# Moving the token-shift mix products from GpSimd to ScalarE, a tensor operand for the LayerNorm epsilon, and the matching start-up counts

A Trainium2 kernel in raw Bass, reviewed for correctness before it was run.

## The reference

~~~python
import numpy as np
import jax
import jax.numpy as jnp
def _softmax(x, axis=-1):
    return jax.nn.softmax(x, axis=axis)
def _gelu(x):
    return jax.nn.gelu(x, approximate=True)
def _silu(x):
    return jax.nn.silu(x)
def _sigmoid(x):
    return jax.nn.sigmoid(x)
def _layernorm(x, axis=-1, eps=1e-05):
    m = jnp.mean(x, axis=axis, keepdims=True)
    v = jnp.var(x, axis=axis, keepdims=True)
    return (x - m) / jnp.sqrt(v + eps)
def _scatter_add(tgt, idx, src, axis=0):
    return tgt.at[idx].add(src)
def _segment_sum(src, seg, n):
    return jax.ops.segment_sum(src, seg, n)
kernel_name = 'mk_seq_postln_d2_jaxref_r4_4da8d8'
def setup_inputs(seed: int=0):
    np.random.seed(seed)
    _w = jnp.asarray
    def _L0_attn_setup():
        import jax, jax.numpy as jnp
        import numpy as np
        B, T, D = (4, 512, 256)
        H, DK = (8, 64)
        EPS = 1e-06
        def _xavier(key, shape):
            fan_in, fan_out = (shape[1], shape[0])
            lim = float(np.sqrt(6.0 / (fan_in + fan_out)))
            return jax.random.uniform(key, shape, jnp.float32, -lim, lim)
        def _phi(u):
            return jax.nn.elu(u) + 1.0
        key = jax.random.key(seed)
        ks = jax.random.split(key, 7)
        x = jax.random.normal(ks[0], (B, T, D), jnp.float32)
        W_Q = _xavier(ks[1], (H * DK, D))
        W_K = _xavier(ks[2], (H * DK, D))
        W_V = _xavier(ks[3], (H * DK, D))
        W_g_w = _xavier(ks[4], (H * DK, D))
        W_g_b = jax.random.normal(ks[5], (H * DK,), jnp.float32) * 0.02
        W_O = _xavier(ks[6], (D, H * DK))
        decay_log = jnp.zeros((H,), jnp.float32)
        return {'x': x, 'W_Q': W_Q, 'W_K': W_K, 'W_V': W_V, 'W_g_w': W_g_w, 'W_g_b': W_g_b, 'W_O': W_O, 'decay_log': decay_log}
    _L0_attn_in = _L0_attn_setup()
    def _L0_ffn_setup():
        import jax, jax.numpy as jnp
        import numpy as np
        DIM = 256
        def _reference_tuple_inner(x, W_r, W_k, W_v, mu_r, mu_k):
            B, T, C = x.shape
            x_prev = jnp.concatenate([jnp.zeros((B, 1, C), x.dtype), x[:, :-1, :]], axis=1)
            xr = mu_r * x + (1.0 - mu_r) * x_prev
            xk = mu_k * x + (1.0 - mu_k) * x_prev
            r = jax.nn.sigmoid(jnp.einsum('btc,dc->btd', xr, W_r))
            k = jnp.einsum('btc,dc->btd', xk, W_k)
            k_act = jnp.square(jax.nn.relu(k))
            out = r * jnp.einsum('btc,dc->btd', k_act, W_v)
            new_state = x[:, -1, :]
            return (out, new_state)
        key = jax.random.key(seed)
        ks = jax.random.split(key, 6)
        B, T, C = (8, 512, DIM)
        x = jax.random.normal(ks[0], (B, T, C), dtype=jnp.float32)
        s = 1.0 / np.sqrt(C)
        W_r = jax.random.uniform(ks[1], (C, C), jnp.float32, -s, s)
        W_k = jax.random.uniform(ks[2], (C, C), jnp.float32, -s, s)
        W_v = jax.random.uniform(ks[3], (C, C), jnp.float32, -s, s)
        mu_r = jax.random.uniform(ks[4], (C,), jnp.float32)
        mu_k = jax.random.uniform(ks[5], (C,), jnp.float32)
        return {'x': x, 'W_r': W_r, 'W_k': W_k, 'W_v': W_v, 'mu_r': mu_r, 'mu_k': mu_k}
    _L0_ffn_in = _L0_ffn_setup()
    def _L1_attn_setup():
        import jax, jax.numpy as jnp
        import numpy as np
        HIDDEN = 256
        NUM_HEADS = 16
        NUM_KV = 4
        HEAD_DIM = HIDDEN // NUM_HEADS
        GROUPS = NUM_HEADS // NUM_KV
        SCALE = HEAD_DIM ** 0.5
        key = jax.random.key(seed)
        ks = jax.random.split(key, 9)
        s = 0.02
        B, N = (4, 512)
        return {'x': jax.random.normal(ks[0], (B, N, HIDDEN), dtype=jnp.float32), 'Wq': jax.random.normal(ks[1], (HIDDEN, NUM_HEADS * HEAD_DIM), dtype=jnp.float32) * s, 'bq': jnp.zeros((NUM_HEADS * HEAD_DIM,), dtype=jnp.float32), 'Wk': jax.random.normal(ks[2], (HIDDEN, NUM_KV * HEAD_DIM), dtype=jnp.float32) * s, 'bk': jnp.zeros((NUM_KV * HEAD_DIM,), dtype=jnp.float32), 'Wv': jax.random.normal(ks[3], (HIDDEN, NUM_KV * HEAD_DIM), dtype=jnp.float32) * s, 'bv': jnp.zeros((NUM_KV * HEAD_DIM,), dtype=jnp.float32), 'Wo': jax.random.normal(ks[4], (NUM_HEADS * HEAD_DIM, HIDDEN), dtype=jnp.float32) * s, 'bo': jnp.zeros((HIDDEN,), dtype=jnp.float32)}
    _L1_attn_in = _L1_attn_setup()
    def _L1_ffn_setup():
        import jax, jax.numpy as jnp
        import numpy as np
        B, S, D_MODEL, D_FF = (4, 512, 256, 1024)
        def _quantum_transform(hidden, theta, w_real, w_imag):
            imag = w_imag * jnp.sin(theta + hidden * 0.1)
            quantum_phase = jnp.cos(theta) * w_real + jnp.sin(theta) * w_imag
            return hidden + quantum_phase * imag * 0.1
        key = jax.random.key(seed)
        ks = jax.random.split(key, 8)
        return {'x': jax.random.normal(ks[0], (B, S, D_MODEL), dtype=jnp.float32), 'W1': jax.random.normal(ks[1], (D_MODEL, D_FF), dtype=jnp.float32) * (1.0 / np.sqrt(D_MODEL)), 'b1': jnp.zeros((D_FF,), dtype=jnp.float32), 'quantum_phases': jax.random.normal(ks[2], (D_FF,), dtype=jnp.float32) * (2.0 * np.pi), 'quantum_weights_real': jax.random.normal(ks[3], (D_FF,), dtype=jnp.float32) * 0.1, 'quantum_weights_imag': jax.random.normal(ks[4], (D_FF,), dtype=jnp.float32) * 0.1, 'W2': jax.random.normal(ks[5], (D_FF, D_MODEL), dtype=jnp.float32) * (1.0 / np.sqrt(D_FF)), 'b2': jnp.zeros((D_MODEL,), dtype=jnp.float32)}
    _L1_ffn_in = _L1_ffn_setup()
    _d = {'L0_attn_x': _L0_attn_in['x'], 'L0_attn_W_Q': _L0_attn_in['W_Q'], 'L0_attn_W_K': _L0_attn_in['W_K'], 'L0_attn_W_V': _L0_attn_in['W_V'], 'L0_attn_W_g_w': _L0_attn_in['W_g_w'], 'L0_attn_W_g_b': _L0_attn_in['W_g_b'], 'L0_attn_W_O': _L0_attn_in['W_O'], 'L0_attn_decay_log': _L0_attn_in['decay_log'], 'L0_ffn_W_r': _L0_ffn_in['W_r'], 'L0_ffn_W_k': _L0_ffn_in['W_k'], 'L0_ffn_W_v': _L0_ffn_in['W_v'], 'L0_ffn_mu_r': _L0_ffn_in['mu_r'], 'L0_ffn_mu_k': _L0_ffn_in['mu_k'], 'L1_attn_Wq': _L1_attn_in['Wq'], 'L1_attn_bq': _L1_attn_in['bq'], 'L1_attn_Wk': _L1_attn_in['Wk'], 'L1_attn_bk': _L1_attn_in['bk'], 'L1_attn_Wv': _L1_attn_in['Wv'], 'L1_attn_bv': _L1_attn_in['bv'], 'L1_attn_Wo': _L1_attn_in['Wo'], 'L1_attn_bo': _L1_attn_in['bo'], 'L1_ffn_W1': _L1_ffn_in['W1'], 'L1_ffn_b1': _L1_ffn_in['b1'], 'L1_ffn_quantum_phases': _L1_ffn_in['quantum_phases'], 'L1_ffn_quantum_weights_real': _L1_ffn_in['quantum_weights_real'], 'L1_ffn_quantum_weights_imag': _L1_ffn_in['quantum_weights_imag'], 'L1_ffn_W2': _L1_ffn_in['W2'], 'L1_ffn_b2': _L1_ffn_in['b2']}
    _x0 = _d['L0_attn_x']
    _d['L0_attn_x'] = jax.random.normal(jax.random.fold_in(jax.random.key(seed), 1), (16, 1024, 256), dtype=_x0.dtype)
    del _x0
    return _d
def reference(L0_attn_x, L0_attn_W_Q, L0_attn_W_K, L0_attn_W_V, L0_attn_W_g_w, L0_attn_W_g_b, L0_attn_W_O, L0_attn_decay_log, L0_ffn_W_r, L0_ffn_W_k, L0_ffn_W_v, L0_ffn_mu_r, L0_ffn_mu_k, L1_attn_Wq, L1_attn_bq, L1_attn_Wk, L1_attn_bk, L1_attn_Wv, L1_attn_bv, L1_attn_Wo, L1_attn_bo, L1_ffn_W1, L1_ffn_b1, L1_ffn_quantum_phases, L1_ffn_quantum_weights_real, L1_ffn_quantum_weights_imag, L1_ffn_W2, L1_ffn_b2):
    def _L0_attn_ref(x, W_Q, W_K, W_V, W_g_w, W_g_b, W_O, decay_log):
        import jax, jax.numpy as jnp
        import numpy as np
        B, T, D = (4, 512, 256)
        H, DK = (8, 64)
        EPS = 1e-06
        def _xavier(key, shape):
            fan_in, fan_out = (shape[1], shape[0])
            lim = float(np.sqrt(6.0 / (fan_in + fan_out)))
            return jax.random.uniform(key, shape, jnp.float32, -lim, lim)
        def _phi(u):
            return jax.nn.elu(u) + 1.0
        b, t, d = x.shape
        q = _phi((x @ W_Q.T).reshape(b, t, H, DK))
        k = _phi((x @ W_K.T).reshape(b, t, H, DK))
        v = (x @ W_V.T).reshape(b, t, H, DK)
        gamma = jax.nn.sigmoid(decay_log)
        g4 = gamma[None, :, None, None]
        g3 = gamma[None, :, None]
        qT = jnp.moveaxis(q, 1, 0)
        kT = jnp.moveaxis(k, 1, 0)
        vT = jnp.moveaxis(v, 1, 0)
        S0 = jnp.zeros((b, H, DK, DK), x.dtype)
        z0 = jnp.zeros((b, H, DK), x.dtype)
        def step(carry, inp):
            S, z = carry
            qt, kt, vt = inp
            S = g4 * S + jnp.einsum('bhi,bhj->bhij', kt, vt)
            z = g3 * z + kt
            num = jnp.einsum('bhij,bhi->bhj', S, qt)
            den = jnp.sum(z * qt, axis=-1, keepdims=True) + EPS
            return ((S, z), num / den)
        _, ys = jax.lax.scan(step, (S0, z0), (qT, kT, vT))
        outputs = jnp.moveaxis(ys, 0, 1)
        gate = jax.nn.sigmoid(x @ W_g_w.T + W_g_b).reshape(b, t, H, DK)
        y = (outputs * gate).reshape(b, t, H * DK)
        return y @ W_O.T
    def _L0_ffn_ref(x, W_r, W_k, W_v, mu_r, mu_k):
        import jax, jax.numpy as jnp
        import numpy as np
        DIM = 256
        def _reference_tuple_inner(x, W_r, W_k, W_v, mu_r, mu_k):
            B, T, C = x.shape
            x_prev = jnp.concatenate([jnp.zeros((B, 1, C), x.dtype), x[:, :-1, :]], axis=1)
            xr = mu_r * x + (1.0 - mu_r) * x_prev
            xk = mu_k * x + (1.0 - mu_k) * x_prev
            r = jax.nn.sigmoid(jnp.einsum('btc,dc->btd', xr, W_r))
            k = jnp.einsum('btc,dc->btd', xk, W_k)
            k_act = jnp.square(jax.nn.relu(k))
            out = r * jnp.einsum('btc,dc->btd', k_act, W_v)
            new_state = x[:, -1, :]
            return (out, new_state)
        return _reference_tuple_inner(x, W_r, W_k, W_v, mu_r, mu_k)[0]
    def _L1_attn_ref(x, Wq, bq, Wk, bk, Wv, bv, Wo, bo):
        import jax, jax.numpy as jnp
        import numpy as np
        HIDDEN = 256
        NUM_HEADS = 16
        NUM_KV = 4
        HEAD_DIM = HIDDEN // NUM_HEADS
        GROUPS = NUM_HEADS // NUM_KV
        SCALE = HEAD_DIM ** 0.5
        B, N, _ = x.shape
        q = x @ Wq + bq
        k = x @ Wk + bk
        v = x @ Wv + bv
        q = q.reshape(B, N, NUM_HEADS, HEAD_DIM).transpose(0, 2, 1, 3)
        q = q.reshape(B, NUM_KV, GROUPS, N, HEAD_DIM).transpose(0, 2, 1, 3, 4)
        k = k.reshape(B, N, NUM_KV, HEAD_DIM).transpose(0, 2, 1, 3)
        v = v.reshape(B, N, NUM_KV, HEAD_DIM).transpose(0, 2, 1, 3)
        scores = jnp.einsum('bghnd,bhsd->bghns', q, k)
        attn = jax.nn.softmax(scores / SCALE, axis=-1)
        out = jnp.einsum('bghns,bhsd->bghnd', attn, v)
        out = out.transpose(0, 3, 1, 2, 4).reshape(B, N, NUM_HEADS * HEAD_DIM)
        return out @ Wo + bo
    def _L1_ffn_ref(x, W1, b1, quantum_phases, quantum_weights_real, quantum_weights_imag, W2, b2):
        import jax, jax.numpy as jnp
        import numpy as np
        B, S, D_MODEL, D_FF = (4, 512, 256, 1024)
        def _quantum_transform(hidden, theta, w_real, w_imag):
            imag = w_imag * jnp.sin(theta + hidden * 0.1)
            quantum_phase = jnp.cos(theta) * w_real + jnp.sin(theta) * w_imag
            return hidden + quantum_phase * imag * 0.1
        hidden = jnp.einsum('bsd,df->bsf', x, W1) + b1
        q = _quantum_transform(hidden, quantum_phases, quantum_weights_real, quantum_weights_imag)
        act = jax.nn.relu(q)
        return jnp.einsum('bsf,fd->bsd', act, W2) + b2
    x = L0_attn_x
    x = _layernorm(x + _L0_attn_ref(x, L0_attn_W_Q, L0_attn_W_K, L0_attn_W_V, L0_attn_W_g_w, L0_attn_W_g_b, L0_attn_W_O, L0_attn_decay_log), axis=-1)
    x = _layernorm(x + _L0_ffn_ref(x, L0_ffn_W_r, L0_ffn_W_k, L0_ffn_W_v, L0_ffn_mu_r, L0_ffn_mu_k), axis=-1)
    x = _layernorm(x + _L1_attn_ref(x, L1_attn_Wq, L1_attn_bq, L1_attn_Wk, L1_attn_bk, L1_attn_Wv, L1_attn_bv, L1_attn_Wo, L1_attn_bo), axis=-1)
    x = _layernorm(x + _L1_ffn_ref(x, L1_ffn_W1, L1_ffn_b1, L1_ffn_quantum_phases, L1_ffn_quantum_weights_real, L1_ffn_quantum_weights_imag, L1_ffn_W2, L1_ffn_b2), axis=-1)
    return x
_drawn_inputs = setup_inputs
def setup_inputs(seed=0):
    import zlib
    import numpy as np
    out = dict(_drawn_inputs(seed))
    spreads = {'L0_attn_decay_log': (0.0, 0.8),
     'L1_attn_bq': (0.0, 0.8),
     'L1_attn_bk': (0.0, 2.0),
     'L1_attn_bv': (0.0, 0.286),
     'L1_attn_bo': (0.0, 0.1),
     'L1_ffn_b1': (0.0, 0.1),
     'L1_ffn_b2': (0.0, 0.1)}
    factors = {'L0_attn_W_Q': 6.817,
     'L0_attn_W_K': 3.438,
     'L0_attn_W_g_b': 8.0,
     'L0_ffn_W_r': 3.137,
     'L0_ffn_mu_r': 6.476,
     'L1_attn_Wq': 8.0,
     'L1_attn_Wk': 8.0,
     'L1_attn_Wv': 8.0,
     'L1_ffn_quantum_phases': 8.0,
     'L1_ffn_quantum_weights_real': 35.694,
     'L1_ffn_quantum_weights_imag': 8.0}
    for name, (base, spread) in spreads.items():
        noise = np.random.default_rng([zlib.crc32(name.encode()), seed]).standard_normal(out[name].shape)
        drawn = base * np.exp(spread * noise) if base else spread * noise
        out[name] = jnp.asarray(drawn.astype(out[name].dtype))
    for name, factor in factors.items():
        out[name] = (out[name] * factor).astype(out[name].dtype)
    return out
~~~

## The kernel before

This version passed the check below.

Parts that the change does not touch are left out, as marked.

~~~python
from contextlib import ExitStack
import numpy as np
import concourse.bass as bass
from concourse import mybir
F32 = mybir.dt.float32
BF16 = mybir.dt.bfloat16
ACT = mybir.ActivationFunctionType
ALU = mybir.AluOpType
AX = mybir.AxisListType
P = 128
T = 1024
D = 256
KD = D // P
HALF = 512
TT = HALF // P
NT = T // P
H0, DK = 8, 64
NP0 = H0 * DK // P
WIN = DK + 1
KV, GR, HD = 4, 4, 16
NF = 1024 // P
KSTACK = 99
LN_EPS = 1e-5
DEN_EPS = 1e-6
MAGIC = 12582912.0
TWO_PI = 6.283185307179586
TURN = 6.2831850
PI_A, PI_B = 6.28125, 0.0019350051879882812
PI_C = TWO_PI - PI_A - PI_B
# ... lines 30 to 130 left out
RING = ("xt", "g", "v", "q", "k", "kn", "yt", "w", "x1", "kf", "rv", "x2", "pq", "pk", "pv", "wo", "x3", "h", "w2")
# ... lines 132 to 167 left out
def program(nc, A, out):
    NB = A["x"].shape[0]
# ... lines 170 to 172 left out
    with ctx:
        def sb(name, shape, dt=F32):
            return ctx.enter_context(nc.sbuf_tensor(name, shape, dt))
        per = {
            "x_in": 16, "init": 2, "xt": 4, "gz": 8, "gate": 8, "vz": 8,
            "neg": 16, "er": 16, "phi": 16, "qs": 8, "kn": 8, "am": 32, "state": 28, "o_step": 32, "o_div": 16, "y": 16,
            "yt": 8, "ln_step": 64, "ln_stat": 32, "ln_eps": 32, "ln_rstd": 32, "ln_done": 32,
            "x1": 4, "mix_tmp": 8, "mix": 8, "kr": 4, "ka": 4, "sg": 8, "rv_mul": 8,
            "x2": 4, "part1": 6, "rest1": 6, "part2": 6, "parts": 6, "v1": 2, "bo": 2,
            "ks": 16 * 6, "k_out": 16, "q_out": 16, "r_out": 16 * KV, "qs0": 16 * 12, "qs1": 16 * 12, "m0": 16 * 6, "m1": 16 * 6, "mx": 2 * KV * GR * NT, "nm": KV, "mt1": KV, "mt_r": KV, "mt2": KV, "m_parts": KV,
# ... lines 183 to 185 left out
        S = {n: ctx.enter_context(nc.semaphore(n)) for n in per}
        filled = [ctx.enter_context(nc.semaphore(f"filled{b}")) for b in range(8)]
        loads = ctx.enter_context(nc.semaphore("constants_loaded"))
        c_pool = ctx.enter_context(nc.semaphore("c_pool"))
        c_act = ctx.enter_context(nc.semaphore("c_act"))
        c_dve = ctx.enter_context(nc.semaphore("c_dve"))
        START = {"ln_step": per["ln_step"], "out": per["out"]}
# ... lines 193 to 197 left out
        w_q1 = sb("w_q1", [P, KD, D])
        w_vk1 = sb("w_vk1", [P, KD, 2 * KV * HD])
        w_o1 = sb("w_o1", [P, KV, D])
        w_f1 = sb("w_f1", [P, KD, NF * P])
        w_f2 = sb("w_f2", [P, NF, D])
        ident = sb("ident", [P, P])
        decay = sb("decay", [P, H0, P])
        q_pow = sb("q_pow", [P, NP0, P])
        k_pow = sb("k_pow", [P, H0])
        c_pow = sb("c_pow", [P, NP0])
        gate_bias = sb("gate_bias", [P, H0 * DK])
        bo_row = sb("bo_row", [P, D])
        b2_row = sb("b2_row", [P, D])
        bv_row = sb("bv_row", [P, KV * HD])
        cols = sb("cols", [P, 64])
        bq, bk = cols[:, 0:2], cols[0:64, 2:3]
        mu, om = cols[:, 4:8], cols[:, 8:12]
        f_b1, f_turn, f_coef = cols[:, 16:24], cols[:, 24:32], cols[:, 32:40]
        minus_half = cols[:, 40:41]
        lg_pair = cols[:, 44:48]
        lg = cols[:, 48:56]
        x_in = sb("x_in", [P, NT, D])
        xn = sb("xn", [P, NT, D])
        r_a = sb("r_a", [P, KD, T + 1])
        x1T, x3T = r_a, r_a
        r_b = sb("r_b", [P, KD * T])
        x0T = r_b[:, 0:KD * HALF].rearrange("p (k n) -> p k n", k=KD)
        x2T = r_b[:, :].rearrange("p (k n) -> p k n", k=KD)
        O_T, R_T = r_b[:, 0:T], r_b[:, T:2 * T]
        r1 = sb("r1", [P, 8192])
        Qs = r1[:, 0:2048].rearrange("p (a n) -> p a n", a=NP0)
        KT = r1[:, 2048:4096].rearrange("p (a n) -> p a n", a=NP0)
        gate = r1[:, 4096:6144].rearrange("p (t n) -> p t n", t=TT)
        Kn = r1[:, 6144:8192].rearrange("p (c a n) -> p c a n", c=TT, a=NP0)
        probs = r1[:, :].rearrange("p (s n) -> p s n", s=8)
        hidden = r1[:, :].rearrange("p (h f n) -> p h f n", h=2, f=NF)
        r2 = sb("r2", [P, 4096])
# ... lines 235 to 253 left out
        yT = r5[:, :].rearrange("p (s n) -> p s n", s=2)
        m_tmp = r5[:, :].rearrange("p (s n) -> p s n", s=2)
        sig = r5[:, 0:512].rearrange("p (s n) -> p s n", s=2)
        prod = r5[:, 512:1024].rearrange("p (s n) -> p s n", s=2)
# ... lines 258 to 270 left out
        ps = [ctx.enter_context(nc.psum_tensor(f"bank{b}", [P, HALF], F32)) for b in range(4, 8)]
        ps03 = ctx.enter_context(nc.psum_tensor("banks", [P, 4, HALF], F32))
# ... lines 273 to 324 left out
        q_dram = nc.dram_tensor("q_scratch", [3, D, T], BF16).ap()
        k_dram = nc.dram_tensor("k_scratch", [3, KV * HD, T], BF16).ap()
        r_dram = nc.dram_tensor("r_scratch", [GR, T], F32).ap()
# ... lines 328 to 334 left out
        N_LOADS = 30
        N_C_ACT, N_C_DVE = 18, 25
# ... lines 337 to 340 left out
        def _(sp):
            def load(dst, src):
                sp.dma_start(dst, src, allow_slow_non_contiguous=True).then_inc(loads, 16)
            for j, n in enumerate(("wq", "wk", "wv", "wg")):
                load(w_in[:, j], A[n].rearrange("(k p) n -> p k n", p=P))
# ... lines 346 to 366 left out
            load(lg, A["dl"].partition_broadcast(P))
            sp.wait_ge(c_pool, 3)
            for i in range(3):
                load(k_stack[96 + i:97 + i, :, :].rearrange("i k n -> i (k n)").rearrange("i (p n) -> i p n", p=32), m_parts[:, i, :])
# ... lines 371 to 402 left out
                        sp.dma_start(r_dram.rearrange("h (s n) -> (h s) n", n=P), sums[:, 1, :]).then_inc(S["r_out"], 16)
                        sp.wait_ge(S["r_out"], at(b, "r_out", 16 * (g + 1)))
                        if g:
                            sp.wait_ge(S["on"], at(b, "on", g))
                        for h in range(GR):
                            sp.dma_start(R_T[32 * h:32 * h + 32, :], r_dram[h, :].partition_broadcast(32)).then_inc(S["r_in"], 16)
        @block.gpsimd
        def _(pool):
            g = nc.gpsimd
            g.memset(ident[:], 0.0).then_inc(c_pool, 1)
            g.memset(m_parts[:], 1.0).then_inc(c_pool, 1)
            pool.wait_ge(c_pool, 2)
            g.affine_select(out=ident[:], in_=ident[:], compare_op=ALU.not_equal, fill=1.0, base=0,
                            pattern=[[-1, P]], channel_multiplier=1).then_inc(c_pool, 1)
            g.iota(back, pattern=[[1, P]], base=0, channel_multiplier=-1, allow_small_or_imprecise_dtypes=True).then_inc(c_pool, 1)
            g.iota(ahead1, pattern=[[1, P]], base=1, channel_multiplier=0, allow_small_or_imprecise_dtypes=True).then_inc(c_pool, 1)
            g.iota(left, pattern=[[0, 1]], base=P - 1, channel_multiplier=-1, allow_small_or_imprecise_dtypes=True).then_inc(c_pool, 1)
            g.memset(minus_half, -0.5).then_inc(c_pool, 1)
            g.memset(v_aug[:], 1.0).then_inc(c_pool, 1)
            g.memset(state[:], 0.0).then_inc(c_pool, 1)
            g.memset(r_a[:, :, 0:1], 0.0).then_inc(c_pool, 1)
            pool.wait_ge(c_act, 2 + H0)
            g.affine_select(out=decay[:], in_=decay[:], compare_op=ALU.is_ge, fill=0.0, base=0,
                            pattern=[[0, H0], [1, P]], channel_multiplier=-1).then_inc(c_pool, 1)
            pool.wait_ge(c_act, N_C_ACT)
            pool.wait_ge(c_dve, N_C_DVE)
            for name, n in START.items():
                g.sem_inc(S[name], n)
            with pool.Fori(0, NB) as b:
                for key in order:
                    k = key[0]
                    if k == "init":
                        g.memset(r2[:], 0.0).then_inc(S["init"], 1)
                        g.memset(r3[:, :].rearrange("p (t n) -> p t n", n=3 * WIN)[:, :, WIN:2 * WIN], 0.0)
                        g.memset(r3[:, :].rearrange("p (t n) -> p t n", n=3 * WIN)[:, :, DK:DK + 1], 1.0)
                        g.memset(r3[:, :].rearrange("p (t n) -> p t n", n=3 * WIN)[:, :, 3 * WIN - 1:3 * WIN],
                                 1.0).then_inc(S["init"], 1)
                    elif k == "o":
                        _, h, c, pp = key
                        pool.wait_ge(S["o_div"], at(b, "o_div", nth(key) + 1))
                        pool.wait_ge(S["gate"], at(b, "gate", h * TT + c + 1))
                        ys = y[:, c % 2, 256 * pp:256 * pp + 256]
                        g.tensor_tensor(ys, ys, gate[:, c, 256 * pp:256 * pp + 256], ALU.mult).then_inc(S["y"], 1)
                    elif k in ("w", "rv", "wo", "w2"):
                        n = ln_index(key)
                        pool.wait_ge(S["ln_stat"], at(b, "ln_stat", n + 1))
                        v = ln_s[:, n % 2, 9:10]
                        g.tensor_scalar(v, ln_s[:, n % 2, 7:8], LN_EPS, 1.0, ALU.add, ALU.mult).then_inc(S["ln_eps"], 1)
                        pool.wait_ge(S["ln_eps"], at(b, "ln_eps", n + 1))
                        g.tensor_tensor(ln_s[:, n % 2, 8:9], v, minus_half, ALU.pow).then_inc(S["ln_rstd"], 1)
                    elif k == "mix":
                        h = key[1]
                        pool.wait_ge(S["x1"], at(b, "x1", 2 * h + 2))
                        for j in range(4):
                            if j >= 2 or h:
                                pool.wait_ge(S["mix"], at(b, "mix", 4 * h + j - 1))
                            g.tensor_scalar(m_tmp[:, j % 2, :], x1T[:, j % 2, h * HALF:(h + 1) * HALF], om[:, j:j + 1], 1.0,
                                            ALU.mult, ALU.mult).then_inc(S["mix_tmp"], 1)
                    elif k == "bo":
                        h = key[1]
                        pool.wait_ge(S["x2"], at(b, "x2", 2 * h + 2))
                        g.tensor_tensor(xn[:, h * TT:(h + 1) * TT, :], xn[:, h * TT:(h + 1) * TT, :],
                                        bo_row[:, :].unsqueeze(1).to_broadcast([P, TT, D]), ALU.add).then_inc(S["bo"], 1)
                    elif k == "b2":
                        pool.wait_ge(S["x3"], at(b, "x3", 4))
                        for h in range(2):
                            g.tensor_tensor(xn[:, h * TT:(h + 1) * TT, :], xn[:, h * TT:(h + 1) * TT, :],
                                            b2_row[:, :].unsqueeze(1).to_broadcast([P, TT, D]), ALU.add).then_inc(S["b2"], 1)
                    elif k == "on":
                        gr = key[1]
                        pool.wait_ge(S["r_in"], at(b, "r_in", 16 * GR * (gr + 1)))
                        g.tensor_tensor(attn[:, gr, :], O_T, R_T, ALU.mult).then_inc(S["on"], 1)
                    elif k == "h":
                        i = nth(key)
                        pool.wait_ge(S["fn"], at(b, "fn", i + 1))
                        g.tensor_tensor(f_n[:, i % 2, :], f_w[:, i % 2, :], f_n[:, i % 2, :], ALU.subtract).then_inc(S["fr"], 1)
        @block.scalar
        def _(act):
            a = nc.scalar.activation
            act.wait_ge(loads, 16 * N_LOADS)
            act.wait_ge(c_dve, 2)
            a(tmp(3), tmp(2), ACT.Exp, scale=-1.0).then_inc(c_act, 1)
            act.wait_ge(c_act, 1)
            a(tmp(4), tmp(3), ACT.Ln, bias=1.0).then_inc(c_act, 1)
            act.wait_ge(c_dve, 8)
            act.wait_ge(c_pool, 6)
            for h in range(H0):
                a(decay[:, h, :], back, ACT.Exp, scale=lg[:, h:h + 1]).then_inc(c_act, 1)
            for p in range(NP0):
                a(q_pow[:, p, :], ahead1, ACT.Exp, scale=lg_pair[:, p:p + 1]).then_inc(c_act, 1)
            a(c_pow[:], lg_pair, ACT.Exp, scale=float(P)).then_inc(c_act, 1)
            a(k_pow[:], lg, ACT.Exp, scale=left).then_inc(c_act, 1)
            act.wait_ge(c_dve, 20)
            a(tmp(5), tmp(9), ACT.Sin, scale=TURN).then_inc(c_act, 1)
            a(tmp(6), tmp(10), ACT.Sin, scale=TURN).then_inc(c_act, 1)
            with act.Fori(0, NB) as b:
                for key in order:
                    k = key[0]
                    if k in ("xt", "x1", "x2", "x3"):
                        _, h, kd = key
                        dst = {"xt": x0T[:, kd, :], "x1": x1T[:, kd, 1 + h * HALF:1 + (h + 1) * HALF],
                               "x2": x2T[:, kd, h * HALF:(h + 1) * HALF],
                               "x3": x3T[:, kd, 1 + h * HALF:1 + (h + 1) * HALF]}[k]
                        (src,) = full(act, b, key)
                        a(dst, src, ACT.Copy).then_inc(S[k], 1)
                    elif k == "g":
                        _, h, t = key
                        act.wait_ge(S["gz"], at(b, "gz", nth(key) + 1))
                        a(gate[:, t, :], gate[:, t, :], ACT.Sigmoid).then_inc(S["gate"], 1)
                    elif k == "v":
# ... lines 513 to 515 left out
                            act.wait_ge(S["init"], at(b, "init", 2))
                        a(Vz[:, t].rearrange("p a n -> p (a n)").rearrange("p (e n) -> p e n", n=WIN * 3)[:, :, 0:DK],
                          src.rearrange("p (a e n) -> p a e n", a=NP0, e=2)[:, :, 0, :], ACT.Copy)
                        a(Vz[:, t].rearrange("p a n -> p (a n)").rearrange("p (e n) -> p e n", n=WIN * 3)[:, :, 2 * WIN:2 * WIN + DK],
                          src.rearrange("p (a e n) -> p a e n", a=NP0, e=2)[:, :, 1, :], ACT.Copy).then_inc(S["vz"], 1)
                    elif k in ("q", "k"):
                        _, h, p = key
                        i = 2 * (h * NP0 + p) + (k == "k")
                        (src,) = full(act, b, key)
                        if i >= 2:
                            act.wait_ge(S["phi"], at(b, "phi", i - 1))
                        a(t_rel[:, i % 2, :], src, ACT.Relu, scale=-1.0).then_inc(S["neg"], 1)
                        act.wait_ge(S["neg"], at(b, "neg", i + 1))
                        a(t_exp[:, i % 2, :], t_rel[:, i % 2, :], ACT.Exp, scale=-1.0).then_inc(S["er"], 1)
                    elif k == "yt":
                        _, h, c = key
                        (src,) = full(act, b, key)
                        a(yT[:, c % 2, :], src, ACT.Copy).then_inc(S["yt"], 1)
                    elif k == "kf":
                        _, h, m = key
                        i = 2 * h + m
                        (src,) = full(act, b, key)
                        a(k_rel[:, m, :], src, ACT.Relu).then_inc(S["kr"], 1)
                        act.wait_ge(S["kr"], at(b, "kr", i + 1))
                        a(k_act[:, m, :], k_rel[:, m, :], ACT.Square).then_inc(S["ka"], 1)
                    elif k == "rv":
                        _, h, t = key
                        (src,) = full(act, b, key)
                        n = h * TT + t
                        if n >= 2:
                            act.wait_ge(S["rv_mul"], at(b, "rv_mul", n - 1))
                        a(sig[:, t % 2, :], src[:, 0:D], ACT.Sigmoid).then_inc(S["sg"], 1)
                    elif k == "pq":
                        _, h, m = key
                        (src,) = full(act, b, key)
                        a(q_parts[:, 0, m, h * HALF:(h + 1) * HALF], src, ACT.Identity, bias=bq[:, m:m + 1]).then_inc(S["part1"], 1)
                    elif k == "pk":
                        h = key[1]
                        (src,) = full(act, b, key)
                        a(k_parts[:, 0, h * HALF:(h + 1) * HALF], src[0:64, :], ACT.Identity, bias=bk).then_inc(S["part1"], 1)
                    elif k == "mt":
                        g = key[1]
                        (src,) = full(act, b, key)
                        if g:
                            act.wait_ge(S["m%d" % ((g - 1) % 2)], at(b, "m0", 48 * (1 + (g - 1) // 2)))
                        a(m_parts[:, 0, :], src[0:32, 0:P], ACT.Copy).then_inc(S["mt1"], 1)
                    elif k == "s":
                        _, g, c, h = key
                        full(act, b, key)
                        lo = 0 if h % 2 == 0 else 2
                        a(probs[:, 4 * (c % 2) + h, :], ps03[:, lo:lo + 2, :].rearrange("p a n -> p (a n)"), ACT.Exp,
                          scale=1.0 / HD ** 0.5).then_inc(S["p"], 1)
                    elif k == "ot":
                        g = key[1]
                        src = full(act, b, key)
                        if g:
                            act.wait_ge(S["on"], at(b, "on", g))
                        a(O_T[:, 0:HALF], src[0], ACT.Copy)
                        a(O_T[:, HALF:T], src[1], ACT.Copy).then_inc(S["o_copy"], 1)
                    elif k in ("h", "hb"):
                        if k == "h":
# ... lines 577 to 579 left out
                            if i >= 2:
                                act.wait_ge(S["fr"], at(b, "fr", i - 1))
                            a(f_w[:, i % 2, :], src, ACT.Identity, bias=f_turn[:, f:f + 1], scale=0.1 / TWO_PI).then_inc(S["fw"], 1)
                        if k == "hb" or key[2]:
                            i = key[1] * NF + key[2] - (k == "h")
                            act.wait_ge(S["fr"], at(b, "fr", i + 1))
                            if i >= 2:
                                act.wait_ge(S["fz"], at(b, "fz", i - 1))
                            a(f_s[:, i % 2, :], f_n[:, i % 2, :], ACT.Sin, scale=TURN).then_inc(S["sin"], 1)
                    elif k == "out":
                        h = key[1]
# ... lines 591 to 594 left out
        def _(dve):
            v = nc.vector
            steps = [0]
            def then(ins):
                steps[0] += 1
                ins.then_inc(c_dve, 1)
                dve.wait_ge(c_dve, steps[0])
            dve.wait_ge(loads, 16 * N_LOADS)
            then(v.tensor_scalar(tmp(1), lg, -1.0, None, ALU.mult))
            then(v.tensor_tensor(tmp(2), tmp(1), lg, ALU.max))
            then(v.tensor_scalar(tmp(1), lg, 0.0, None, ALU.min))
# ... lines 606 to 608 left out
            then(v.tensor_copy(lg_pair[64:128], lg[64:128, 1:H0:2]))
            dve.wait_ge(c_pool, 4)
            then(v.tensor_scalar(back, back, 0.0, None, ALU.max))
            then(v.tensor_scalar(om, mu, -1.0, 1.0, ALU.mult, ALU.add))
            then(v.tensor_scalar(tmp(7), f_turn, 1.0 / TWO_PI, MAGIC, ALU.mult, ALU.add))
            then(v.tensor_scalar(tmp(7), tmp(7), MAGIC, None, ALU.subtract))
            for part in (PI_A, PI_B, PI_C):
                then(v.scalar_tensor_tensor(f_turn, tmp(7), -part, f_turn, ALU.mult, ALU.add))
            then(v.tensor_scalar(f_turn, f_turn, 1.0 / TWO_PI, None, ALU.mult))
            then(v.tensor_scalar(tmp(8), f_turn, MAGIC, MAGIC, ALU.add, ALU.subtract))
            then(v.tensor_tensor(tmp(9), f_turn, tmp(8), ALU.subtract))
            then(v.tensor_scalar(tmp(10), f_turn, 0.25, None, ALU.add))
            then(v.tensor_scalar(tmp(8), tmp(10), MAGIC, MAGIC, ALU.add, ALU.subtract))
            then(v.tensor_tensor(tmp(10), tmp(10), tmp(8), ALU.subtract))
            then(v.scalar_tensor_tensor(f_turn, f_b1, 0.1 / TWO_PI, f_turn, ALU.mult, ALU.add))
            dve.wait_ge(c_act, N_C_ACT)
            then(v.tensor_tensor(tmp(6), tmp(6), f_coef, ALU.mult))
            then(v.tensor_tensor(tmp(5), tmp(5), tmp(0), ALU.mult))
            then(v.tensor_tensor(tmp(5), tmp(5), tmp(6), ALU.add))
            then(v.tensor_tensor(tmp(5), tmp(5), tmp(0), ALU.mult))
            then(v.tensor_scalar(f_coef, tmp(5), 0.1, None, ALU.mult))
            dve.wait_ge(c_pool, 11)
            def norm_stats(b, n, psum, resid, key):
                xs, st = ln_x[:, n % 2, :], ln_s[:, n % 2, :]
                if n >= 2:
                    dve.wait_ge(S["ln_done"], at(b, "ln_done", n - 1))
                v.tensor_tensor(xs, resid, psum, ALU.add).then_inc(S["ln_step"], 1)
                dve.wait_ge(S["ln_step"], at(b, "ln_step", 2 * n + 1))
                v.bn_stats(st[:, 0:6], xs).then_inc(S["ln_step"], 1)
                dve.wait_ge(S["ln_step"], at(b, "ln_step", 2 * n + 2))
                v.bn_aggr(st[:, 6:8], st[:, 0:6]).then_inc(S["ln_stat"], 1)
            with dve.Fori(0, NB) as b:
                for key in order:
                    k = key[0]
                    if k == "g":
                        _, h, t = key
                        (src,) = full(dve, b, key)
                        if h:
                            dve.wait_ge(S["y"], at(b, "y", 2 * (t + 1)))
                        v.tensor_tensor(gate[:, t, :], src, gate_bias[:], ALU.add).then_inc(S["gz"], 1)
                    elif k in ("q", "k"):
                        _, h, p = key
                        i = 2 * (h * NP0 + p) + (k == "k")
                        (src,) = full(dve, b, key)
                        dve.wait_ge(S["er"], at(b, "er", i + 1))
                        if k == "k":
                            v.scalar_tensor_tensor(KT[:, p, :], src, 0.0, t_exp[:, i % 2, :], ALU.max, ALU.add).then_inc(S["phi"], 1)
                        else:
                            if i == 0:
                                dve.wait_ge(S["init"], at(b, "init", 1))
                            v.scalar_tensor_tensor(Qbd[0:64, p, 0, :], src[0:64], 0.0, t_exp[0:64, i % 2, :],
                                                   ALU.max, ALU.add)
                            v.scalar_tensor_tensor(Qbd[64:128, p, 1, :], src[64:128], 0.0, t_exp[64:128, i % 2, :],
                                                   ALU.max, ALU.add).then_inc(S["phi"], 1)
                            dve.wait_ge(S["phi"], at(b, "phi", i + 1))
                            for e in range(2):
                                rows = slice(64 * e, 64 * e + 64)
                                last = v.tensor_tensor(Qs[rows, p, :].rearrange("p (c n) -> p c n", c=TT),
                                                       Qbd[rows, p, e, :].rearrange("p (c n) -> p c n", c=TT),
                                                       q_pow[rows, p, :].unsqueeze(1).to_broadcast([64, TT, P]), ALU.mult)
                            last.then_inc(S["qs"], 1)
                    elif k == "kn":
                        _, h, p = key
                        (src,) = full(dve, b, key)
                        v.tensor_tensor(Kn[:, :, p, :].rearrange("p c (e n) -> p c e n", e=2),
                                        src.rearrange("p (c e n) -> p c e n", c=TT, e=2),
                                        k_pow[:, 2 * p:2 * p + 2].unsqueeze(1).unsqueeze(3).to_broadcast([P, TT, 2, DK]),
                                        ALU.mult).then_inc(S["kn"], 1)
                    elif k == "a":
                        _, h, c, pp = key
                        for j in range(2):
# ... lines 680 to 682 left out
                            v.tensor_tensor(Am[:, p, :], src[:, 0:2 * P],
                                            decay[:, 2 * p:2 * p + 2, :].rearrange("p e n -> p (e n)"), ALU.mult).then_inc(S["am"], 1)
                    elif k == "u":
                        _, h, c, pp = key
# ... lines 687 to 700 left out
                    elif k == "o":
# ... lines 702 to 704 left out
                        heads = src[:, 0:4 * WIN].rearrange("p (e n) -> p e n", n=WIN)
                        v.tensor_scalar(den[:, n % 2, 0, :], heads[:, :, DK], DEN_EPS, None, ALU.add).then_inc(S["o_step"], 1)
                        dve.wait_ge(S["o_step"], at(b, "o_step", 2 * n + 1))
                        v.reciprocal(den[:, n % 2, 1, :], den[:, n % 2, 0, :]).then_inc(S["o_step"], 1)
                        dve.wait_ge(S["o_step"], at(b, "o_step", 2 * n + 2))
                        v.tensor_tensor(y[:, c % 2, 256 * pp:256 * pp + 256].rearrange("p (e n) -> p e n", e=4), heads[:, :, 0:DK],
                                        den[:, n % 2, 1, :].unsqueeze(2).to_broadcast([P, 4, DK]), ALU.mult).then_inc(S["o_div"], 1)
                    elif k == "w":
                        _, h, c = key
# ... lines 714 to 719 left out
                    elif k == "mix":
                        h = key[1]
                        for j in range(4):
                            dve.wait_ge(S["mix_tmp"], at(b, "mix_tmp", 4 * h + j + 1))
                            v.scalar_tensor_tensor(mixed[:, j // 2, j % 2, :], x1T[:, j % 2, 1 + h * HALF:1 + (h + 1) * HALF],
                                                   mu[:, j:j + 1], m_tmp[:, j % 2, :], ALU.mult, ALU.add).then_inc(S["mix"], 1)
                    elif k == "rv":
                        _, h, t = key
# ... lines 728 to 730 left out
                        if n >= 2:
                            dve.wait_ge(S["ln_step"], at(b, "ln_step", 2 * (8 + n - 2) + 1))
                        v.tensor_tensor(prod[:, t % 2, :], sig[:, t % 2, :], src[:, D:2 * D], ALU.mult).then_inc(S["rv_mul"], 1)
                        dve.wait_ge(S["rv_mul"], at(b, "rv_mul", n + 1))
                        norm_stats(b, 8 + n, prod[:, t % 2, :], xn[:, n, :], key)
                    elif k in ("pq", "pk"):
# ... lines 737 to 744 left out
                        dve.wait_ge(S["part1"], at(b, "part1", i + 1))
                        v.scalar_tensor_tensor(left_over, src, bias, parts[0], ALU.add, ALU.subtract).then_inc(S["rest1"], 1)
                        dve.wait_ge(S["rest1"], at(b, "rest1", i + 1))
                        v.tensor_copy(parts[1], left_over).then_inc(S["part2"], 1)
                        dve.wait_ge(S["part2"], at(b, "part2", i + 1))
                        v.tensor_tensor(parts[2], left_over, parts[1], ALU.subtract).then_inc(S["parts"], 1)
                    elif k == "pv":
                        h = key[1]
                        (src,) = full(dve, b, key)
                        v.tensor_tensor(v_aug[:, h * TT:(h + 1) * TT, :, 0:HD],
                                        src.rearrange("p (t n) -> p t n", t=TT)[:, :, 0:KV * HD].rearrange("p t (k d) -> p t k d", k=KV),
                                        bv_row[:, :].rearrange("p (k d) -> p k d", k=KV).unsqueeze(1).to_broadcast([P, TT, KV, HD]),
                                        ALU.add).then_inc(S["v1"], 1)
                    elif k == "mx":
                        _, g, n = key
                        for j in range(2):
                            (src,) = full(dve, b, key + (j,))
                            v.tensor_reduce(neg2[:, n, j:j + 1], src, AX.X, ALU.max, negate=True).then_inc(S["mx"], 1)
                        if n == GR * NT - 1:
                            dve.wait_ge(S["mx"], at(b, "mx", 2 * (g + 1) * GR * NT))
# ... lines 765 to 785 left out
                    elif k in ("h", "hb"):
                        if k == "h":
                            i = nth(key)
                            dve.wait_ge(S["fw"], at(b, "fw", i + 1))
                            if i >= 2:
                                dve.wait_ge(S["sin"], at(b, "sin", i - 1))
                            v.tensor_scalar(f_n[:, i % 2, :], f_w[:, i % 2, :], MAGIC, MAGIC, ALU.add, ALU.subtract).then_inc(S["fn"], 1)
                        if k == "hb" or key[2]:
                            h, f = key[1], key[2] - (k == "h")
                            i = h * NF + f
                            dve.wait_ge(S["sin"], at(b, "sin", i + 1))
                            (src,) = full(dve, b, ("h", h, f))
                            v.scalar_tensor_tensor(f_z[:, i % 2, :], f_s[:, i % 2, :], f_coef[:, f:f + 1], src,
                                                   ALU.mult, ALU.add).then_inc(S["fz"], 1)
                            dve.wait_ge(S["fz"], at(b, "fz", i + 1))
                            v.tensor_scalar(hidden[:, h, f, :], f_z[:, i % 2, :], f_b1[:, f:f + 1], 0.0, ALU.add, ALU.max).then_inc(S["act"], 1)
                    elif k == "w2":
                        _, h, t = key
# ... lines 804 to 807 left out
                        norm_stats(b, 24 + n, src[:, 0:D], xn[:, n, :], key)
                    elif k == "nb":
                        n = 8 * key[1] + key[2]
                        dve.wait_ge(S["ln_rstd"], at(b, "ln_rstd", n + 1))
                        v.tensor_scalar(xn[:, n % 8, :], ln_x[:, n % 2, :], ln_s[:, n % 2, 6:7], ln_s[:, n % 2, 8:9],
                                        ALU.subtract, ALU.mult).then_inc(S["ln_done"], 1)
        @block.tensor
        def _(pe):
            mm = nc.tensor.matmul
            def product(dst, terms):
                for i, (lhsT, rhs) in enumerate(terms):
                    last = mm(dst, lhsT, rhs, start=(i == 0), stop=(i == len(terms) - 1))
                return last
            def turn(key, tiles):
                (o,) = [bank[k] for k in plan[key][0]]
                for i, t in enumerate(tiles):
                    last = nc.tensor.transpose(o[0:t.shape[1], i * P:i * P + t.shape[0]], t, ident[:])
                last.then_inc(fills(key), 1)
            pe.wait_ge(c_pool, 11)
            pe.wait_ge(c_dve, N_C_DVE)
            with pe.Fori(0, NB) as b:
                for key in order:
                    k = key[0]
                    if k == "xt":
                        _, h, kd = key
                        pe.wait_ge(S["x_in"], at(b, "x_in", 16))
                        take(pe, b, key)
                        turn(key, [x_in[:, h * TT + t, kd * P:(kd + 1) * P] for t in range(TT)])
                    elif k in ("x1", "x2", "x3"):
                        _, h, kd = key
                        stage = int(k[1]) - 1
                        pe.wait_ge(S["ln_done"], at(b, "ln_done", 8 * stage + TT * (h + 1)))
                        take(pe, b, key)
                        turn(key, [xn[:, h * TT + t, kd * P:(kd + 1) * P] for t in range(TT)])
                    elif k in ("g", "v"):
                        _, h, t = key
                        pe.wait_ge(S["xt"], at(b, "xt", 2 * h + 2))
# ... lines 845 to 908 left out
                    elif k == "kf":
                        _, h, m = key
                        pe.wait_ge(S["mix"], at(b, "mix", 4 * h + 4))
                        take(pe, b, key)
                        product(bank[plan[key][0][0]],
# ... lines 914 to 930 left out
                    elif k == "pk":
                        h = key[1]
                        take(pe, b, key)
                        product(bank[plan[key][0][0]][0:64, :],
                                [(w_vk1[:, kd, 64:128], x2T[:, kd, h * HALF:(h + 1) * HALF]) for kd in range(KD)]).then_inc(fills(key), 1)
                    elif k == "pv":
                        h = key[1]
# ... lines 938 to 942 left out
                    elif k == "mx":
# ... lines 944 to 948 left out
                        for j in range(2):
                            take(pe, b, key + (j,))
                            mm(bank[plan[key + (j,)][0][0]], q_stack[0:96, g % 2, h, t * P:(t + 1) * P],
                               k_stack[0:96, g, j * HALF:(j + 1) * HALF], start=True, stop=True).then_inc(fills(key + (j,)), 1)
                    elif k == "mt":
                        g = key[1]
# ... lines 955 to 987 left out
                    elif k == "h":
# ... lines 989 to 992 left out
                        product(bank[plan[key][0][0]],
                                [(w_f1[:, kd, f * P:(f + 1) * P], x3T[:, kd, 1 + h * HALF:1 + (h + 1) * HALF]) for kd in range(KD)])\
                            .then_inc(fills(key), 1)
                    elif k == "w2":
# ... lines 997 to 1002 left out
INPUTS = {
# ... lines 1004 to 1010 left out
TRANSPOSED = ("wq", "wk", "wv", "wg", "wo", "fr", "fk", "fv")
def kernel(**inputs):
    import concourse.bacc as bacc
    from concourse.bass_utils import run_bass_kernel_spmd
    nc = bacc.Bacc("TRN2", target_bir_lowering=False, num_devices=1,
                    dynamic_dma_scratch_size=1024)
    arrays, A = {}, {}
    for name, long in INPUTS.items():
        a = np.asarray(inputs[long])
        if name in TRANSPOSED:
            a = a.T
        if name == "Wo":
            padded = np.zeros((KV, GR, 2 * HD, D), a.dtype)
            padded[:, :, :HD] = a.reshape(GR, KV, HD, D).transpose(1, 0, 2, 3)
            a = padded.reshape(KV * P, D)
        a = np.ascontiguousarray(a)
        arrays[name] = a
        A[name] = nc.dram_tensor(name, a.shape, mybir.dt.from_np(a.dtype), kind="ExternalInput").ap()
    shape = arrays["x"].shape
    out = nc.dram_tensor("out", shape, F32, kind="ExternalOutput").ap()
    program(nc, A, out)
    r = run_bass_kernel_spmd(nc, [arrays], core_ids=[0])
    return r.results[0]["out"]
~~~

## The change

The change takes `tensor_scalar` work off GpSimd. The `om * x_prev` products of the token-shift mix become ScalarE `ACT.Copy` activations with a per-partition scale, and the LayerNorm epsilon becomes a constant column added with `tensor_tensor`. The extra constant raises the final `c_pool` count from 11 to 12, and the waits on it follow. A settled `c_dve` wait is placed before `bn_aggr`, and the builder's value cache is turned off so that register-based semaphore targets are computed afresh.

~~~diff
--- before.py
+++ after.py
@@ -212,9 +212,9 @@
         cols = sb("cols", [P, 64])
         bq, bk = cols[:, 0:2], cols[0:64, 2:3]
         mu, om = cols[:, 4:8], cols[:, 8:12]
         f_b1, f_turn, f_coef = cols[:, 16:24], cols[:, 24:32], cols[:, 32:40]
-        minus_half = cols[:, 40:41]
+        minus_half, ln_eps = cols[:, 40:41], cols[:, 41:42]
         lg_pair = cols[:, 44:48]
         lg = cols[:, 48:56]
         x_in = sb("x_in", [P, NT, D])
         xn = sb("xn", [P, NT, D])
@@ -417,8 +417,9 @@
             g.iota(back, pattern=[[1, P]], base=0, channel_multiplier=-1, allow_small_or_imprecise_dtypes=True).then_inc(c_pool, 1)
             g.iota(ahead1, pattern=[[1, P]], base=1, channel_multiplier=0, allow_small_or_imprecise_dtypes=True).then_inc(c_pool, 1)
             g.iota(left, pattern=[[0, 1]], base=P - 1, channel_multiplier=-1, allow_small_or_imprecise_dtypes=True).then_inc(c_pool, 1)
             g.memset(minus_half, -0.5).then_inc(c_pool, 1)
+            g.memset(ln_eps, LN_EPS).then_inc(c_pool, 1)
             g.memset(v_aug[:], 1.0).then_inc(c_pool, 1)
             g.memset(state[:], 0.0).then_inc(c_pool, 1)
             g.memset(r_a[:, :, 0:1], 0.0).then_inc(c_pool, 1)
             pool.wait_ge(c_act, 2 + H0)
@@ -446,19 +447,11 @@
                     elif k in ("w", "rv", "wo", "w2"):
                         n = ln_index(key)
                         pool.wait_ge(S["ln_stat"], at(b, "ln_stat", n + 1))
                         v = ln_s[:, n % 2, 9:10]
-                        g.tensor_scalar(v, ln_s[:, n % 2, 7:8], LN_EPS, 1.0, ALU.add, ALU.mult).then_inc(S["ln_eps"], 1)
+                        g.tensor_tensor(v, ln_s[:, n % 2, 7:8], ln_eps, ALU.add).then_inc(S["ln_eps"], 1)
                         pool.wait_ge(S["ln_eps"], at(b, "ln_eps", n + 1))
                         g.tensor_tensor(ln_s[:, n % 2, 8:9], v, minus_half, ALU.pow).then_inc(S["ln_rstd"], 1)
-                    elif k == "mix":
-                        h = key[1]
-                        pool.wait_ge(S["x1"], at(b, "x1", 2 * h + 2))
-                        for j in range(4):
-                            if j >= 2 or h:
-                                pool.wait_ge(S["mix"], at(b, "mix", 4 * h + j - 1))
-                            g.tensor_scalar(m_tmp[:, j % 2, :], x1T[:, j % 2, h * HALF:(h + 1) * HALF], om[:, j:j + 1], 1.0,
-                                            ALU.mult, ALU.mult).then_inc(S["mix_tmp"], 1)
                     elif k == "bo":
                         h = key[1]
                         pool.wait_ge(S["x2"], at(b, "x2", 2 * h + 2))
                         g.tensor_tensor(xn[:, h * TT:(h + 1) * TT, :], xn[:, h * TT:(h + 1) * TT, :],
@@ -530,8 +523,16 @@
                     elif k == "yt":
                         _, h, c = key
                         (src,) = full(act, b, key)
                         a(yT[:, c % 2, :], src, ACT.Copy).then_inc(S["yt"], 1)
+                    elif k == "mix":
+                        h = key[1]
+                        act.wait_ge(S["x1"], at(b, "x1", 2 * h + 2))
+                        for j in range(4):
+                            if j >= 2 or h:
+                                act.wait_ge(S["mix"], at(b, "mix", 4 * h + j - 1))
+                            a(m_tmp[:, j % 2, :], x1T[:, j % 2, h * HALF:(h + 1) * HALF], ACT.Copy,
+                              scale=om[:, j:j + 1]).then_inc(S["mix_tmp"], 1)
                     elif k == "kf":
                         _, h, m = key
                         i = 2 * h + m
                         (src,) = full(act, b, key)
@@ -626,17 +627,18 @@
             then(v.tensor_tensor(tmp(5), tmp(5), tmp(0), ALU.mult))
             then(v.tensor_tensor(tmp(5), tmp(5), tmp(6), ALU.add))
             then(v.tensor_tensor(tmp(5), tmp(5), tmp(0), ALU.mult))
             then(v.tensor_scalar(f_coef, tmp(5), 0.1, None, ALU.mult))
-            dve.wait_ge(c_pool, 11)
+            dve.wait_ge(c_pool, 12)
             def norm_stats(b, n, psum, resid, key):
                 xs, st = ln_x[:, n % 2, :], ln_s[:, n % 2, :]
                 if n >= 2:
                     dve.wait_ge(S["ln_done"], at(b, "ln_done", n - 1))
                 v.tensor_tensor(xs, resid, psum, ALU.add).then_inc(S["ln_step"], 1)
                 dve.wait_ge(S["ln_step"], at(b, "ln_step", 2 * n + 1))
                 v.bn_stats(st[:, 0:6], xs).then_inc(S["ln_step"], 1)
                 dve.wait_ge(S["ln_step"], at(b, "ln_step", 2 * n + 2))
+                dve.wait_ge(c_dve, N_C_DVE)
                 v.bn_aggr(st[:, 6:8], st[:, 0:6]).then_inc(S["ln_stat"], 1)
             with dve.Fori(0, NB) as b:
                 for key in order:
                     k = key[0]
@@ -822,9 +824,9 @@
                 (o,) = [bank[k] for k in plan[key][0]]
                 for i, t in enumerate(tiles):
                     last = nc.tensor.transpose(o[0:t.shape[1], i * P:i * P + t.shape[0]], t, ident[:])
                 last.then_inc(fills(key), 1)
-            pe.wait_ge(c_pool, 11)
+            pe.wait_ge(c_pool, 12)
             pe.wait_ge(c_dve, N_C_DVE)
             with pe.Fori(0, NB) as b:
                 for key in order:
                     k = key[0]
@@ -1027,7 +1029,8 @@
         arrays[name] = a
         A[name] = nc.dram_tensor(name, a.shape, mybir.dt.from_np(a.dtype), kind="ExternalInput").ap()
     shape = arrays["x"].shape
     out = nc.dram_tensor("out", shape, F32, kind="ExternalOutput").ap()
+    nc.disable_value_cache = True
     program(nc, A, out)
     r = run_bass_kernel_spmd(nc, [arrays], core_ids=[0])
     return r.results[0]["out"]
~~~

## The check

The check is the build for the chip, then a run in the instruction-level simulator with its race detector on. The run must end, and the outputs must be finite and agree with the reference within bounds. The ways it can end:

A. it passes
B. a data race: two accesses to the same memory (SBUF, PSUM or DRAM) that nothing orders, a PSUM bank conflict among them
C. a semaphore race: a wait that different increments can meet, or an increment or clear that is not ordered with a wait and can change what the wait sees
D. deadlock or hang: instructions wait on each other for ever, whether the build finds the cycle, the simulator stops, or the run times out
E. NaN or inf turns up in an output or on the way
F. wrong values: finite, but they differ from the reference by more than the check allows
G. a read of memory that was never written or still holds another tile's data, or an access out of bounds
H. the build refuses the kernel: no space, an operand or instruction that the hardware rules do not allow, or a check of the builder such as low-precision accumulation
I. the chip stops the program with an error

## The review, before the run

**Start-up counts.** Pool now increments `c_pool` as follows: ident 1, m_parts 2, select 3, back 4, ahead1 5, left 6, minus_half 7, ln_eps 8, v_aug 9, state 10, r_a 11, decay 12. The early waits for 3, 4 and 6 still name the same instructions. DVE and PE now wait for 12. Safe.

**`ln_eps`.** Column 41 is free among the visible slices of `cols`. Pool reads it after `ln_stat`, which DVE raises only after its wait for `c_pool` 12. Safe.

**`dve.wait_ge(c_dve, N_C_DVE)`.** The count stays at 25 once the prologue is over, so the wait always passes.

**`om` on ScalarE.** DVE writes it early in the prologue, and ScalarE has waited for `c_dve` 20. The zero column of `r_a` reaches ScalarE through PE's wait for 12 and the bank fills. Safe.

**`mix_tmp` and `mix` counts.** There are four increments per half, eight per trip, as `per` says. Product `j` waits for `4 * h + j - 1`, which frees slot `j % 2` from the mix of `j - 2`. This covers `m_tmp` against itself. ScalarE produces `x1` itself before the mix, so no cycle appears.

**Numerics.** A Copy scaled by an fp32 column is the same single product as before. A pointer scale is already used with Exp; Copy with one is a small build risk.

**The memory under `m_tmp`.** This deserves the least trust. `m_tmp`, `yT`, `sig` and `prod` all lie in `r5`. `m_tmp[:, 0]` is `r5[0:512]`, exactly the two `sig` slots. `m_tmp[:, 1]` is `r5[512:1024]`, exactly the two `prod` slots.

The order of the halves can be inferred. `mixed[:, j // 2, j % 2, :]` has no half index, and DVE's mix branch waits only for `mix_tmp`. DVE may overwrite `mixed` for half 1 only if it has already passed the `rv` keys of half 0, whose fills show that PE has read it. So `mix(1)` follows `rv(0, 3)` in `order`.

In the old version Pool ran `rv(0, 3)` before `mix(1)`. That branch does `pool.wait_ge(S["ln_stat"], at(b, "ln_stat", n + 1))` with n = 11. DVE raises this count after the `prod` multiply and after `norm_stats` has read `prod`. The reuse of `r5` was therefore ordered by Pool's unrelated LayerNorm wait.

ScalarE has no such wait. At `rv(0, 3)` it waits for `rv_mul` to reach n - 1 = 2, then writes `sig[:, 1]`. At `mix(1)` it waits for:
- `x1` = 4, its own increments. PE gates those transposes on `ln_done` 8, which is stage 0 only.
- `mix` = 3 for j = 0 and 4 for j = 1. Both were reached in half 0.

So at j = 0 ScalarE may overwrite `sig` while DVE still has to read it for t = 2 and t = 3 (`rv_mul` 3 and 4). At j = 1 it may overwrite `prod` while DVE is still multiplying into it or `norm_stats` is reading it as `psum`. Only j = 2 and j = 3 wait for a half-1 DVE mix, and by then both writes have gone out.

Bank recycling is unlikely to close this. With a ring of four, `x1(1, 1)` would wait only for the bank of `rv(0, 1)`; with eight, for `x1(0, 1)`. Even a ring of two would show `rv_mul` 4 but not the later read of `prod`. DVE is also likely to be late, because its LayerNorm steps wait on Pool and `ln_done`.

The hidden `order` could still rescue it if `x2(0)` came before `mix(1)`, since `x2(0)` needs `ln_done` 12. Placing the second half of the FFN first is more natural.

**Half 0.** The `yT` reads by PE precede the `x1` transposes on PE, so ScalarE's first `m_tmp` writes are ordered.

**`disable_value_cache`.** It costs more register work; a small build risk.

Chances: A 21%, B 62%, C 2%, D 4%, E 1%, F 3%, G 1%, H 5%, I 1%.

Forecast: B.

## The result

The version failed with a data race.

~~~text
RaceCondition: Single-core race (core 0)
WRITE(r5) without proper synchronization with prior op READ(r5) which is DVE instruction #263, but this WRITE is only synchronized with DVE instructions through #258.
Prior Instruction I-4547 : DVE TensorTensor wait:S[ln_step]>=R[DVE_tmp_4544] out=[dt.float32@r5_set+512:[[1024, 128], [1, 256]]] in=[dt.float32@r5_set:[[1024, 128], [1, 256]], dt.float32@banks_set+1280:[[2048, 128], [1, 256]]] op=AluOpType.mult  update:S[rv_mul]++1
Current Instruction I-1595 : ACT Activation wait:S[mix]>=R[Activation_tmp_1592] out=[dt.float32@r5_set:[[1024, 128], [1, 512]]] in=[dt.float32@r_a_set+512:[[2050, 128], [1, 512]], 0, dt.float32@cols_set+8:[[64, 128], [1, 1]], 0] func=ActivationFunctionType.Copy  update:S[mix_tmp]++1
~~~

## The repair

A later version passed the same check. Against the failing version:

~~~diff
--- before.py
+++ after.py
@@ -521,18 +521,20 @@
                         act.wait_ge(S["neg"], at(b, "neg", i + 1))
                         a(t_exp[:, i % 2, :], t_rel[:, i % 2, :], ACT.Exp, scale=-1.0).then_inc(S["er"], 1)
                     elif k == "yt":
                         _, h, c = key
                         (src,) = full(act, b, key)
                         a(yT[:, c % 2, :], src, ACT.Copy).then_inc(S["yt"], 1)
                     elif k == "mix":
                         h = key[1]
                         act.wait_ge(S["x1"], at(b, "x1", 2 * h + 2))
+                        if h:
+                            act.wait_ge(S["ln_step"], at(b, "ln_step", 2 * (8 + TT - 1) + 1))
                         for j in range(4):
                             if j >= 2 or h:
                                 act.wait_ge(S["mix"], at(b, "mix", 4 * h + j - 1))
                             a(m_tmp[:, j % 2, :], x1T[:, j % 2, h * HALF:(h + 1) * HALF], ACT.Copy,
                               scale=om[:, j:j + 1]).then_inc(S["mix_tmp"], 1)
                     elif k == "kf":
                         _, h, m = key
                         i = 2 * h + m
                         (src,) = full(act, b, key)
@@ -630,20 +632,20 @@
             then(v.tensor_scalar(f_coef, tmp(5), 0.1, None, ALU.mult))
             dve.wait_ge(c_pool, 12)
             def norm_stats(b, n, psum, resid, key):
                 xs, st = ln_x[:, n % 2, :], ln_s[:, n % 2, :]
                 if n >= 2:
                     dve.wait_ge(S["ln_done"], at(b, "ln_done", n - 1))
                 v.tensor_tensor(xs, resid, psum, ALU.add).then_inc(S["ln_step"], 1)
                 dve.wait_ge(S["ln_step"], at(b, "ln_step", 2 * n + 1))
                 v.bn_stats(st[:, 0:6], xs).then_inc(S["ln_step"], 1)
+                dve.wait_ge(c_dve, N_C_DVE)
                 dve.wait_ge(S["ln_step"], at(b, "ln_step", 2 * n + 2))
-                dve.wait_ge(c_dve, N_C_DVE)
                 v.bn_aggr(st[:, 6:8], st[:, 0:6]).then_inc(S["ln_stat"], 1)
             with dve.Fori(0, NB) as b:
                 for key in order:
                     k = key[0]
                     if k == "g":
                         _, h, t = key
                         (src,) = full(dve, b, key)
                         if h:
                             dve.wait_ge(S["y"], at(b, "y", 2 * (t + 1)))
~~~

## Which parts matter

Each of these was run through the same check:

- only the part of the repair at lines 530 to 530 (from `for j in range(4):`) of the failing version: passed the check
- only the part of the repair at lines 639 to 640 (from `dve.wait_ge(S["ln_step"], at(b, "ln_step", 2 * n + 2))`) of the failing version: failed with a data race, as before

## Why

**The shared bytes.** `m_tmp`, `sig` and `prod` are views of one tensor, `r5`. `m_tmp[:, 0, :]` is `r5[0:512]`, which is both `sig` slots (`sig = r5[:, 0:512]`). `m_tmp[:, 1, :]` is `r5[512:1024]`, which is both `prod` slots. The change left the layout alone and moved the writer of `m_tmp` from GpSimd to ScalarE.

**Reading the message.** The current instruction is an ACT Copy that writes 512 elements from the start of `r5`. Its input is `r_a` at 512 and its scale is `cols` at 8. Those are `om[:, 0:1]` and `h * HALF` with h = 1, so it is `mix` of half 1, j = 0.

The prior instruction is the DVE line `v.tensor_tensor(prod[:, t % 2, :], sig[:, t % 2, :], src[:, D:2 * D], ALU.mult)`. It reads `sig` slot 0 and writes `prod` slot 0, so t is 0 or 2. Before the sigmoid at n = 2, ScalarE waits for `rv_mul` 1, which orders the product at t = 0. The unordered product is therefore t = 2 of half 0.

**Why nothing orders it.** At n = 3, the last `rv` key of half 0, ScalarE waits for `rv_mul` to reach n - 1 = 2, the product at t = 1. At `mix` of half 1 it waits for `x1` = 4, which counts its own increments, and for `mix` = 4 + 0 - 1 = 3, which half 0 already met. None of these implies `rv_mul` 3.

The tool's numbers agree with this. If #258 is the product at t = 1, the add, `bn_stats` and `bn_aggr` are #259 to #261. One normalisation step at #262 would then make the product at t = 2 #263.

The j = 1 write has the same fault against `prod`. Its wait, `mix` = 4, is also met by half 0, and `norm_stats` still has to read `prod`. The printed message covers only the j = 0 write.

**Why the old version was ordered.** GpSimd ran the LayerNorm branch for the `rv` keys. At n = 11 it did `pool.wait_ge(S["ln_stat"], at(b, "ln_stat", n + 1))`, and DVE raises that count after `norm_stats` has read `prod`. The protection of `r5` rode on that wait. ScalarE has no such branch, so the move lost it.

**The repair.** `act.wait_ge(S["ln_step"], at(b, "ln_step", 2 * (8 + TT - 1) + 1))` waits for 2 * 11 + 1 = 23. That is the first increment of `norm_stats` at n = 11, raised by the add that reads `prod` at t = 3. DVE issues this add only after `dve.wait_ge(S["rv_mul"], at(b, "rv_mul", n + 1))` with n = 3, so both late products are done. One wait thus covers the last reads of `sig` and the last read of `prod`. This supplies the missing order and does not merely silence the check.

Had `mix` of half 1 come before the `rv` key n = 3 in ScalarE's order, this wait could never be met. The repaired version runs to the end, so that order is settled, although `order` itself is left out.

This wait alone passed the check. Swapping the two waits before `bn_aggr` alone failed with a data race as before, so the swap has nothing to do with the fault.

**Not settled.** The message does not say which wait carried ScalarE to #258, and what fills #259 to #262 is inferred. It does not show whether any value came out wrong. A wait on `rv_mul` 4 would cover `sig` but not the later read of `prod`; not run.

## On a chip

It could do harm on a chip: if ScalarE ran ahead of VectorE, a product would read shift data in place of the sigmoid gate, or `prod` and `m_tmp` would overwrite each other, giving finite wrong values with no error from the code's side. This rests on the code and on the Trainium skill's "Trainium Architecture — The Big Picture", which says that engines run in parallel, synchronise only through semaphores, and that unsynchronised access to the same memory is a real hazard. No chip run is shown, and timing may hide it.

## The review in hindsight

The review forecast B and named the place the tool reported: the j = 0 write of `mix` in half 1 over the `sig` slots that DVE still has to read. Two steps decided it. It laid the `r5` views over each other. It then asked what had ordered the reuse before the move, and found GpSimd's `ln_stat` wait at n = 11 in a branch that ScalarE does not have.

It closed the tempting escapes with numbers: `rv_mul` reaches only 2, `x1` counts ScalarE's own increments, and `mix` 3 and 4 are met in half 0. The product at t = 2 is among those it listed as exposed.

It inferred from the missing half index in `mixed` that `mix` of half 1 follows the `rv` keys of half 0. The passing repair confirms that. No real flaw shows. The `c_dve` wait that it cleared is outside the fault: the run with the new `ln_step` wait alone left it where it was and passed.

## What to carry to other kernels

When an operation moves to another engine, list the waits the old engine had already passed on behalf of its other work, because they may be what ordered the operation's buffers. For every view that shares a tensor with the moved output, find the last reader and writer under the other names, and point to a wait on the new engine that covers them. A wait that counts the engine's own increments, or a value reached before that last use, adds no order against another engine's last use. Choose the wait that follows the last use: here the add that reads `prod`, counted as `ln_step` 23, covered `sig` and `prod` together.
